# A change to a kernel

A Trainium2 kernel in raw Bass. Each change is traced through the code before it is run; then its result is given, and at the end why.

## The inputs

From the reference program:

~~~python
kernel_name = 'mk_seq_postln_d1_jaxref_r8_41af75'
~~~

The reference program's inputs, by name, type and shape:

~~~text
L0_attn_hidden_states: float32 [8, 512, 128]
L0_attn_W_in: float32 [512, 128]
L0_attn_conv_w: float32 [256, 4]
L0_attn_conv_b: float32 [256]
L0_attn_log_dt: float32 [256]
L0_attn_log_A_real: float32 [256, 8]
L0_attn_A_imag: float32 [256, 8]
L0_attn_C_re: float32 [256, 8]
L0_attn_C_im: float32 [256, 8]
L0_attn_D: float32 [256]
L0_attn_W_out: float32 [128, 256]
L0_ffn_gate_w: float32 [8, 128]
L0_ffn_gate_b: float32 [8]
L0_ffn_expert_bias: float32 [8]
L0_ffn_w1: float32 [8, 128, 512]
L0_ffn_b1: float32 [8, 512]
L0_ffn_w2: float32 [8, 512, 128]
L0_ffn_b2: float32 [8, 128]
~~~

## The kernel

This version passes the check below. Parts that the changes do not touch are left out, as marked.

~~~python
import math
from contextlib import ExitStack
import numpy as np
import concourse.bass as bass
from concourse import mybir
F32 = mybir.dt.float32
I32 = mybir.dt.int32
U32 = mybir.dt.uint32
ALU = mybir.AluOpType
ACT = mybir.ActivationFunctionType
AX = mybir.AxisListType
P = 128
BATCH, SEQ, DM = 8, 512, 128
CHAN, STATES, TAPS = 256, 8, 4
EXPERTS, DFF = 8, 512
TOKENS = BATCH * SEQ
CHUNK = P
CHUNKS = SEQ // CHUNK
TILES = TOKENS // P
PAIRS = TILES // 2
GH = 8
GROUPS = CHAN // GH
LAGS = CHUNKS - 1
SCOLS = LAGS * BATCH
KLEN = CHUNK + 1
KROW = 2 * CHUNK
BLOCKS = TILES + EXPERTS - 1
REGION = TOKENS + P
QUADS = TILES // 4
# ... lines 30 to 32 left out
FCH = DFF // P
# ... lines 34 to 40 left out
X_BANKS, Z_BANKS = (0, 1, 4, 5), (2, 3, 6, 7)
A_BATCH = 4
XPAD = TAPS - 1
EARLY = 14
ROWS_RING, OUT_RING, STAGE_RING, DEEP = 12, 8, 4, 4
X1_RING = 8
def wait_past(engine, semaphore, count):
    if not isinstance(count, int) or count > 0:
        engine.wait_ge(semaphore, count)
def wait_apart(engine, semaphore, count):
# ... lines 51 to 57 stand in the diff
    toeplitz = bass.AP(kext.tensor, 0, [[1, P], [KROW, CHAN], [1, CHUNK]])
# ... lines 59 to 72 stand in the diff
        CR = sb("CR", [P, GROUPS * KLEN])
        TR = sb("TR", [P, T_SLOTS * GH * CHUNK])
        RE = sb("RE", [P, 4096 + 3840])
        RW, EN = RE[:, 0:4096], RE[:, 4096:]
        Btab = BR[:, :].rearrange("p (m r n g) -> p m r n g", m=3, r=2, g=GROUPS)
        Ctab = CR[:, :].rearrange("p (g j) -> p g j", g=GROUPS)
# ... lines 79 to 82 left out
        decay_row = RW[:, 0:2048]
        turns_row = RW[:, 2048:4096]
        decay = RE[:, 0:3 * 2048].rearrange("p (m c) -> p m c", m=LAGS)
        XT = sb("XT", [P, A_BATCH, XPAD + SEQ])
        Win = sb("Win", [P, 2 * CHAN])
# ... lines 88 to 94 stand in the diff
        sm = EN[:, 2048:2816].rearrange("p (i g) -> p i g", i=24)
        smt = EN[:, 3584:3584 + 2 * GROUPS].rearrange("p (i g) -> p i g", i=2)
        quarter = sb("quarter", [P, 1])
        tau = sb("tau", [P, LAGS])
        jrow = EN[:, 2976:2976 + KLEN]
        phase = sb("phase", [P, 1])
        epscol = sb("epscol", [P, 1])
        mask16 = sb("mask16", [P, 2 * GH])
        mask8 = sb("mask8", [P, GH])
        Kx = TR[:, 4096:4096 + 2 * KROW].rearrange("p (j c) -> p j c", j=2)
        dskip = sb("dskip", [P, 2])
        ident = sb("ident", [P, P])
# ... lines 107 to 131 stand in the diff
        pos = late(216, 4 * X1_RING, U32).rearrange("p (s k) -> p s k", s=X1_RING)
        posf = late(44, 4)
        tail = late(48, EXPERTS, I32)
        ebase = late(56, EXPERTS)
        free_row = late(64, EXPERTS)
        total = late(72, EXPERTS)
        brow = late(352, BLOCKS + 1)
        bexpf = late(136, BLOCKS + 1)
        bexp = late(176, BLOCKS + 1, I32)
        cnt = late(80, 4 * EXPERTS).rearrange("p (i e) -> p i e", e=EXPERTS)
# ... lines 142 to 149 stand in the diff
        B2 = CR[:, 0:1024].rearrange("p (e d) -> p e d", e=EXPERTS)
        rows_home = X[:, :, :].rearrange("p c t -> p (c t)")
        XS = rows_home[:, 0:ROWS_RING * ROW].rearrange("p (s c) -> p s c", s=ROWS_RING)
        F = rows_home[:, 2048:2048 + OUT_RING * DM].rearrange("p (s c) -> p s c", s=OUT_RING)
        stage_home = Z[:, :, :].rearrange("p t c -> p (t c)")
# ... lines 155 to 164 stand in the diff
        s_win = sem("w_in_loaded")
        s_cw = sem("conv_loaded")
        s_late = sem("late_weights_loaded")
# ... lines 168 to 173 stand in the diff
        s_wx = sem("conv_weights_ready")
        s_const = sem("constants_ready")
        s_pstep = sem("pool_step")
# ... lines 177 to 197 left out
        s_xb = sem("x_biased")
# ... lines 199 to 212 left out
        s_v = sem("states_ready")
        s_y = sem("group_done")
        s_yc = sem("mixer_output_copied")
# ... lines 216 to 235 stand in the diff
        s_pl = sem("places_step")
        s_oh = sem("one_hot_ready")
        s_cp = sem("counts_ready")
        s_pos = sem("positions_ready")
        s_be2 = sem("block_experts_ready")
        s_sc = [sem(f"rows_dispatched{k}") for k in range(X1_RING)]
        s_rconst = sem("routing_constants_ready")
# ... lines 243 to 248 left out
        s_b1 = sem("first_biases_loaded")
# ... lines 250 to 262 left out
        def block_of(step, behind):
            n = step - behind
            return n if 0 <= n < BLOCKS else None
# ... lines 266 to 276 stand in the diff
        block = ctx.enter_context(nc.Block(no_gpsimd_drain=True))
        @block.sync
        def _(sp):
            sp.dma_start(prm[:, :, :], states).then_inc(s_params, 16)
            sp.dma_start(cw_row[:, :], conv_w.rearrange("t c -> (t c)").unsqueeze(0)).then_inc(s_cw, 16)
            for b in range(2, A_BATCH):
                load_batch(sp, b)
            sp.dma_start(cbias[:, :], conv_b.to_broadcast([P, CHAN])).then_inc(s_cb, 16)
            sp.dma_start(dskip[:, :], d_skip).then_inc(s_late, 16)
            sp.dma_start(gwT[:, :], gate_w_t).then_inc(s_late, 16)
            sp.dma_start(gbias[:, 0, :], gate_b.to_broadcast([P, EXPERTS])).then_inc(s_late, 16)
            sp.dma_start(gbias[:, 1, :], expert_bias.to_broadcast([P, EXPERTS])).then_inc(s_late, 16)
            sp.wait_ge(s_dec, 2)
            sp.dma_start(rows_dram[0, :].rearrange("(n g) -> n g", g=GROUPS), sm[0:64, AR, :]).then_inc(s_rows, 16)
            sp.dma_start(rows_dram[1, :].rearrange("(n g) -> n g", g=GROUPS), sm[0:64, TURNS, :]).then_inc(s_rows, 16)
            sp.wait_ge(s_rows, 32)
            sp.dma_start(decay_row, rows_dram[0:1, :].to_broadcast([P, 2048])).then_inc(s_rowl, 16)
            sp.dma_start(turns_row, rows_dram[1:2, :].to_broadcast([P, 2048])).then_inc(s_rowl, 16)
            for b in range(A_BATCH, BATCH):
                sp.wait_ge(s_a, (b - A_BATCH) * 2 + 2)
                load_batch(sp, b)
            sp.wait_ge(s_kx, 3)
            sp.dma_start(kext.rearrange("(j p) c -> p j c", p=P), Kx[:, :, :]).then_inc(s_kd, 16)
            sp.wait_ge(s_kd, 16)
            def load_toeplitz(r, k):
                group = r * T_SLOTS + k
                if not isinstance(r, int):
                    sp.wait_ge(s_tm, group - (T_SLOTS - 1))
# ... lines 305 to 337 stand in the diff
                sp.dma_start(slots_dram[bass.ds(row, P), :], empty_row).then_inc(s_tails, 16)
            w1_rows = w1.rearrange("e d f -> (e d) f")
            last_row = EXPERTS * REGION + (spare - 1) * P
            def load_slots(n, row):
                slot, turn = n % ROWS_RING, n // ROWS_RING
# ... lines 343 to 345 left out
                sp.dma_start(XS[:, slot, :], slots_dram[bass.ds(row, P), :]).then_inc(s_xs[slot], 16)
            def stage_weights(n, e):
                wait_past(sp, s_up, n - (STAGE_RING - 1))
                sp.dma_start(WS[:, n % STAGE_RING, :], w1_rows[bass.ds(e * P, P), :]).then_inc(s_ws[n % STAGE_RING], 16)
# ... lines 350 to 354 left out
            for k in range(X1_RING):
                sp.wait_ge(s_sc[k], QUADS // X1_RING * 64)
# ... lines 357 to 371 left out
        def _(pool):
            nc.gpsimd.memset(XT[:, :, 0:XPAD], 0.0).then_inc(s_pad, 1)
            nc.gpsimd.iota(jrow[:, :], [[1, KLEN]], base=0, channel_multiplier=0, allow_small_or_imprecise_dtypes=True)
            nc.gpsimd.iota(tau[:, :], [[CHUNK, LAGS]], base=CHUNK - 1, channel_multiplier=-1,
                           allow_small_or_imprecise_dtypes=True)\
# ... lines 377 to 379 left out
            nc.gpsimd.affine_select(out=mask16[:, :], in_=mask16[:, :], compare_op=ALU.is_ge, fill=0.0, base=0,
                                    pattern=[[-GH, 2 * GH]], channel_multiplier=1).then_inc(s_pstep, 1)
            pool.wait_ge(s_pstep, 2)
            nc.gpsimd.affine_select(out=mask16[:, :], in_=mask16[:, :], compare_op=ALU.is_ge, fill=0.0, base=GH - 1,
                                    pattern=[[GH, 2 * GH]], channel_multiplier=-1).then_inc(s_pstep, 1)
            pool.wait_ge(s_pstep, 3)
            nc.gpsimd.tensor_tensor(mask8[:, :], mask16[:, 0:GH], mask16[:, GH:2 * GH], ALU.add).then_inc(s_const, 1)
            nc.gpsimd.memset(Sel, 0.0).then_inc(s_sel0, 1)
            nc.gpsimd.memset(Kx[:, :, :], 0.0).then_inc(s_const, 1)
# ... lines 389 to 392 left out
            nc.gpsimd.affine_select(out=ident[:, :], in_=ident[:, :], compare_op=ALU.is_equal, fill=0.0, base=0,
                                    pattern=[[-1, P]], channel_multiplier=1).then_inc(s_const, 1)
            def group_tables(r, k):
# ... lines 396 to 399 left out
                nc.gpsimd.tensor_tensor(
                    BC[:, k, 0:LAGS, :].rearrange("p m (r n) -> p m r n", r=2),
                    Btab[:, :, :, :, one].rearrange("p m r n g -> p m r (n g)"),
                    falls.unsqueeze(2).to_broadcast([P, LAGS, 2, GH * STATES]), ALU.mult).then_inc(s_bc, 1)
# ... lines 404 to 406 left out
            pool.wait_ge(s_a, PAIRS)
            for k in range(2):
                group_tables(0, k)
            with pool.Fori(1, GROUPS // 2) as r:
# ... lines 411 to 426 stand in the diff
            nc.gpsimd.memset(empty_row[:, TOKEN_COL:TOKEN_COL + 1].bitcast(U32), NO_TOKEN).then_inc(s_rconst, 1)
            nc.gpsimd.memset(x1_tokens[:, :, TOKEN_COL + 1:], 0.0)
# ... lines 429 to 435 stand in the diff
            nc.gpsimd.memset(before, 1.0).then_inc(s_rconst, 1)
# ... lines 437 to 443 stand in the diff
                wait_apart(pool, s_f7, n + 1)
                pool.indirect_dma_start(
                    out_rows, bass.IndirectOffsetOnAxis(XS[:, n % ROWS_RING, TOKEN_COL:TOKEN_COL + 1].bitcast(U32), 0),
                    F[:, slot, :], None, bounds_check=TOKENS - 1, oob_is_err=False).then_inc(s_out[slot], 16)
        @block.scalar
        def _(act):
            act.dma_start(Win[:, :], w_in_t).then_inc(s_win, 16)
# ... lines 451 to 456 left out
            nc.scalar.activation(sm[:, TH, :], sm[:, AR, :], ACT.Tanh, scale=0.5).then_inc(s_tanh, 1)
            act.wait_ge(s_ang, 1)
            nc.scalar.activation(smt[:, :, :], smt[:, :, :], ACT.Sin, scale=TWO_PI).then_inc(s_sin1, 1)
            def c_decay(groups):
                for g in groups:
                    last = nc.scalar.activation(Ctab[:, g, :], jrow[:, :], ACT.Exp, scale=sm[:, AR, g:g + 1])
                last.then_inc(s_ce, 1)
# ... lines 464 to 467 left out
            nc.scalar.activation(sm[:, T4, :], sm[:, T3, :], ACT.Sqrt).then_inc(s_hyp, 1)
            def keep_z(i, k):
                n = i * 4 + k
                act.wait_ge(s_a, n + 1)
                nc.scalar.activation(z_pairs[:, :, k % 2, :, bass.ds(i * 2 + k // 2, 1)].rearrange("p c j b -> p j (c b)"),
                                     bank[Z_BANKS[k]][:, :].rearrange("p (j c) -> p j c", j=2), ACT.Copy).then_inc(s_z, 1)
# ... lines 474 to 509 left out
            act.wait_ge(s_xb, PAIRS - 4)
# ... lines 511 to 514 left out
            act.wait_ge(s_xb, PAIRS)
            silu_x(0, slice(BATCH - 2, BATCH))
            def group_input(r, k):
                g = r * 2 + k
                wait_past(act, s_tm, g - 1)
                nc.scalar.activation(XG[:, k, :, :], X[:, bass.ds(g * GH, GH), :], ACT.Copy).then_inc(s_xg, 1)
            def group_product(r, k):
                g = r * 2 + k
                wait_past(act, s_y, g - 1)
# ... lines 524 to 530 stand in the diff
                group_input(0, k)
            for r in range(1, GROUPS // T_SLOTS):
                silu_x(r, slice(BATCH - 2, BATCH))
            act.wait_ge(s_x, 2 * (GROUPS // T_SLOTS))
            act.wait_ge(s_z, PAIRS)
# ... lines 536 to 545 left out
            with act.Fori(1, GROUPS // 2 - 1) as r:
                groups_and_gate(r)
            for k in range(2):
                group_product(GROUPS // 2 - 1, k)
# ... lines 550 to 588 stand in the diff
                row = act.value_load(tail[0:1, e:e + 1], min_val=0, max_val=EXPERTS * REGION - P)
                act.dma_start(slots_dram[bass.ds(row, P), :], empty_row).then_inc(s_tails, 16)
            def copy_slots(step):
                n = block_of(step, 0)
                if n is not None:
                    act.wait_ge(s_ep, n + 1)
                    wait_past(act, s_up, n - (DEEP - 1))
                    nc.scalar.activation(XsT[:, n % DEEP, :], bank[4 + n % 2][:, 0:P], ACT.Copy).then_inc(s_ext, 1)
# ... lines 597 to 603 left out
            def bias_and_relu(step, experts):
                n = block_of(step, 1)
                if n is not None:
                    slot = n % DEEP
                    act.wait_ge(s_up, n + 1)
                    wait_past(act, s_dn, n - (DEEP - 1))
                    for c in range(FCH):
                        last = nc.scalar.activation(HT[:, slot, c * P:c * P + P], bank[n % 4][:, c * P:c * P + P], ACT.Relu,
                                                    bias=B1[:, bass.ds(experts[n % 4] * FCH + c, 1)])
                    last.then_inc(s_ht, 1)
            act.wait_ge(s_b1, 16)
# ... lines 615 to 623 left out
        def _(dve):
# ... lines 625 to 630 left out
            ts = nc.vector.tensor_scalar
            stt = nc.vector.scalar_tensor_tensor
# ... lines 633 to 650 left out
            def bias(i, k):
# ... lines 652 to 657 left out
            def state_turns(i, step):
                lag = tau[:, LAG_ORDER[i] - 1:LAG_ORDER[i]]
                for half in range(2):
                    row = turns_row[:, half * 1024:half * 1024 + 1024]
# ... lines 662 to 733 left out
            def c_turns(half):
                for g in range(half * 16, half * 16 + 16):
                    last = ts(turnsC[:, g, :], jrow[:, :], sm[:, TURNS, g:g + 1], sm[:, PHI, g:g + 1], ALU.mult, ALU.add)
# ... lines 737 to 766 left out
            bias(2, 0)
            state_turns(1, 3)
            bias(2, 1)
            dve.wait_ge(s_const, 2)
# ... lines 771 to 777 stand in the diff
            state_turns(2, 0)
            state_turns(2, 1)
            bias(2, 2)
            state_turns(2, 2)
            bias(2, 3)
# ... lines 783 to 785 left out
            def states(r, k):
                g = r * 2 + k
                dve.wait_ge(s_s, g + 1)
                wait_past(dve, s_y, g - 1)
# ... lines 790 to 792 left out
            def output(r, k):
                g = r * 2 + k
                group = X[:, bass.ds(g * GH, GH), :].rearrange("p h t -> p (h t)")
                gates = Z[:, bass.ds(g * GH, GH), :].rearrange("p h t -> p (h t)")
                dve.wait_ge(s_zs, r + 1)
# ... lines 798 to 803 stand in the diff
            with dve.Fori(1, GROUPS // 2) as r:
                states(r, 0)
# ... lines 806 to 883 stand in the diff
            done(tt(c(0), free_row, ebase, ALU.subtract))
            done(ts(c(1), c(0), 1.0 / P, (P - 1.0) / P - 0.5 + 0.5 / P, ALU.mult, ALU.add))
            done(ts(c(1), c(1), MAGIC, MAGIC, ALU.add, ALU.subtract))
            done(nc.vector.tensor_tensor_scan(c(2), ones[:, 0:1].to_broadcast([P, EXPERTS]), c(1), 0.0, ALU.mult, ALU.add))
# ... lines 888 to 901 left out
            def residual(n):
# ... lines 903 to 905 left out
                tt(F[:, slot, :], bank[6 + n % 2][:, 0:P], XS[:, n % ROWS_RING, 0:DM], ALU.add).then_inc(s_f1, 1)
            def scale_of(n):
                slot = n % DEEP
                dve.wait_ge(s_f5, n + 1)
                nc.vector.reciprocal(ers[:, slot:slot + 1], esd[:, slot:slot + 1]).then_inc(s_f6, 1)
# ... lines 911 to 915 left out
            def normalize(n):
                slot, deep = n % OUT_RING, n % DEEP
                dve.wait_ge(s_f6, n + 1)
                ts(F[:, slot, :], F[:, slot, :], emv[:, deep, 0:1], ers[:, deep:deep + 1], ALU.subtract, ALU.mult)\
                  .then_inc(s_f7, 1)
# ... lines 921 to 942 left out
        def _(pe):
            mm = nc.tensor.matmul
            def project(i, k):
                n = i * 4 + k
                batch = i * 2 + k // 2
# ... lines 948 to 953 left out
                for j in range(2):
# ... lines 955 to 960 left out
                    last = mm(bank[Z_BANKS[k]][:, j * CHAN:(j + 1) * CHAN], XT[:, slot, at:at + CHUNK], Win[:, CHAN:],
# ... lines 962 to 975 left out
            for q in range(4):
                for strip in range(4):
                    for half in range(2):
                        g = half * 16 + strip * 4 + q
                        last = mm(bank[4 + half][strip * 32:strip * 32 + 32, 0:CHUNK], Sel[:, g, :], Ctab[:, g, 0:CHUNK],
# ... lines 981 to 984 left out
            def mix(r, k):
# ... lines 986 to 992 left out
                for lag in range(LAGS):
                    cols = SCOLS - lag * BATCH
                    last = mm(out_s[:, :, lag * BATCH:], BC[:, k % 2, lag, :], xg[:, :, 0:cols], start=(lag == 0),
                              stop=(lag == LAGS - 1))
                last.then_inc(s_s, 1)
                pe.wait_ge(s_t[k], (r + 1) * 16)
                wait_past(pe, s_yt, g - 1)
                for h in range(GH):
                    at, part = h // 4 * P, h % 4 * TILES
                    last = mm(yt[part:part + TILES, at:at + P], xg[:, h, :], Tring[:, k, h, :], start=True, stop=True)
                last.then_inc(s_tm, 1)
            def finish(r, k):
# ... lines 1005 to 1013 left out
                mm(y[:, 0:GH * TILES].rearrange("p (h t) -> p h t", h=GH)[:, :, BATCH:], BC[:, slot, LAGS, :],
                   V[:, slot, :, :], start=False, stop=True).then_inc(s_y, 1)
            pe.wait_ge(s_z, PAIRS)
            pe.wait_ge(s_kx, 2)
            pe.wait_ge(s_const, 3)
            mix(0, 0)
            for k in range(1, T_SLOTS):
                mix(0, k)
                finish(0, k - 1)
            with pe.Fori(1, GROUPS // T_SLOTS) as r:
# ... lines 1024 to 1092 stand in the diff
                n = block_of(step, 0)
                if n is not None:
                    pe.wait_ge(s_xs[n % ROWS_RING], (n // ROWS_RING + 1) * 16)
                    wait_past(pe, s_ext, n - 1)
                    nc.tensor.transpose(bank[4 + n % 2][:, 0:P], XS[:, n % ROWS_RING, 0:DM], ident[:, :]).then_inc(s_ep, 1)
            def up(step):
                n = block_of(step, 1)
                if n is not None:
# ... lines 1101 to 1104 left out
                    for c in range(FCH):
                        last = mm(bank[n % 4][:, c * P:c * P + P], WS[:, stage, c * P:c * P + P], XsT[:, n % DEEP, :],
                                  start=True, stop=True)
                    last.then_inc(s_up, 1)
            def down(step, experts):
                n = block_of(step, 2)
                if n is not None:
# ... lines 1112 to 1114 left out
                    for c in range(FCH):
                        last = mm(bank[6 + n % 2][:, 0:P], HT[:, n % DEEP, c * P:c * P + P],
                                  W2[:, e, c * DM:(c + 1) * DM].rearrange("p e d -> p (e d)"),
                                  start=(c == 0), stop=(c == FCH - 1))
                    last.then_inc(s_dn, 1)
            experts = ()
            for step in range(BLOCKS + 2):
                transpose_slots(step)
                up(step)
# ... lines 1124 to 1131 stand in the diff
    from concourse import mybir as _mybir
    from concourse.bass_utils import run_bass_kernel_spmd as _run
    a = {name: _np.asarray(value) for name, value in inputs.items()}
    def by_group(x):
        return x.reshape((GH, GROUPS) + x.shape[1:]).swapaxes(0, 1).reshape(x.shape)
    def by_state(x):
        x = x.reshape(GH, GROUPS, STATES).transpose(0, 2, 1).reshape(GH * STATES, GROUPS)
        return _np.concatenate([x, x])
# ... lines 1140 to 1146 stand in the diff
        "conv_b": by_group(a["L0_attn_conv_b"])[None],
        "states": _np.stack([by_state(x) for x in (
# ... lines 1149 to 1155 stand in the diff
        "w1": a["L0_ffn_w1"],
        "b1": a["L0_ffn_b1"].reshape(EXPERTS, FCH, P).transpose(2, 0, 1).reshape(P, EXPERTS * FCH),
        "w2": a["L0_ffn_w2"],
        "b2": a["L0_ffn_b2"],
# ... lines 1160 to 1170 left out
~~~

## The check

Each version is built for the chip and then run in the instruction-level simulator with its race detector on. The run must end, and the outputs must be finite and agree with the reference within bounds. A version can fail by a data race, a semaphore race, a deadlock, NaN or inf, wrong values, a read of memory that it has not written, or a refusal by the build. The simulator fills memory that was never written with NaN and refuses most reads of bytes that still belong to an earlier tile.

## Change 1, to the kernel above

~~~diff
--- before.py
+++ after.py
@@ -51,7 +51,7 @@
     if not isinstance(count, int) or count > 0:
         engine.wait_ge(semaphore, count)
         engine.nop(nofuse=True)
-def build(nc, hidden, hidden_t, w_in_t, conv_w, conv_b, states, d_skip, w_out_t, gate_w_t,
+def build(nc, hidden_t, w_in_t, conv_w, conv_b, states, d_skip, w_out, gate_w_t,
           gate_b, expert_bias, w1, b1, w2, b2, out):
     kext = nc.dram_tensor("kernel_rows", [CHAN, KROW], F32).ap()
     rows_dram = nc.dram_tensor("decay_and_turns", [2, GH * STATES * GROUPS], F32).ap()
@@ -59,14 +59,16 @@
     spare = BLOCKS - TILES
     slots_dram = nc.dram_tensor("dispatched_rows", [EXPERTS * REGION + spare * P, ROW], F32).ap()
     out_rows = out.rearrange("b l d -> (b l) d")
-    hidden_rows = hidden.rearrange("b l d -> (b l) d")
     ctx = ExitStack()
     with ctx:
         def sb(name, shape, dt=F32):
             return ctx.enter_context(nc.sbuf_tensor(name, shape, dt))
         def sem(name):
             return ctx.enter_context(nc.semaphore(name))
-        bank = [ctx.enter_context(nc.psum_tensor(f"bank{i}", [P, 512], F32)) for i in range(8)]
+        banks = ctx.enter_context(nc.psum_tensor("banks", [P, 8 * 512], F32))
+        bank = [banks[:, i * 512:(i + 1) * 512] for i in range(8)]
+        def backwards(i, at, count):
+            return bass.AP(banks[:, :].tensor, i * 512 + at, [[8 * 512, P], [CHUNK, count], [-1, CHUNK]])
         X = sb("X", [P, CHAN, TILES])
         Z = sb("Z", [P, CHAN, TILES])
         BR = sb("BR", [P, 3 * 4096])
@@ -88,7 +90,7 @@
         Wx = sb("Wx", [P, TAPS, CHAN])
         cbias = sb("cbias", [P, CHAN])
         BC = Wx[:, :, :].rearrange("p t c -> p (t c)").rearrange("p (k m c) -> p k m c", k=2, m=4)
-        V = XT[:, 0:2, 0:GH * SCOLS].rearrange("p k (h c) -> p k h c", h=GH)
+        V = Win[:, 0:2 * GH * SCOLS].rearrange("p (k h c) -> p k h c", k=2, h=GH)
         cw_row = TR[0:1, 5120:5120 + TAPS * CHAN]
         one_row = TR[0:1, 6144:6144 + P]
         prm = EN[:, 2816:2976].rearrange("p (i g) -> p i g", i=5)
@@ -107,25 +109,24 @@
         LATE = 2048 + 384
         before = CR[:, LATE:LATE + P]
         ones = CR[:, LATE + P:LATE + 2 * P]
-        WoT = CR[:, LATE + 256:LATE + 512].rearrange("p (j d) -> p j d", j=2)
+        w_out_d = cbias[:, :]
+        centre = sb("centre", [P, DM + EXPERTS])
+        Wo = Wx[:, :, :].rearrange("p t c -> p (t c)")[:, 0:2 * (DM + EXPERTS)].rearrange("p (j c) -> p j c", j=2)
         gwT = sb("gwT", [P, EXPERTS])
-        gbias = sb("gbias", [P, 2, EXPERTS])
+        gbias = sb("gbias", [P, 3, EXPERTS])
         XG = EN[:, 2816:3328].rearrange("p (k h t) -> p k h t", k=2, h=GH)
         YT = EN[:, 3328:3840].rearrange("p (k c) -> p k c", k=2)
-        GT = RW[:, 1024:2048].rearrange("p (k c) -> p k c", k=4)
-        HR = EN[:, 2048:2560].rearrange("p (k c) -> p k c", k=4)
-        X1T = RW[:, 2560:3072].rearrange("p (k c) -> p k c", k=4)
-        R = RW[:, 3072:4096].rearrange("p (s k c) -> p s k c", s=2, k=4)
+        GT = RW[:, 0:2048].rearrange("p (s k c) -> p s k c", s=2, k=4)
+        square = RW[:, 2048:2048 + DM]
         X1 = TR[:, 0:4 * X1_RING * ROW].rearrange("p (s k c) -> p s k c", s=X1_RING, k=4)
         x1_tokens = TR[:, 0:4 * X1_RING * ROW].rearrange("p (t c) -> p t c", c=ROW)
         empty_row = TR[:, 4 * X1_RING * ROW:(4 * X1_RING + 1) * ROW]
-        st = sb("st", [P, 4, 6])
-        mv = sb("mv", [P, 4, 2])
-        sd = sb("sd", [P, 4])
-        rs = sb("rs", [P, 2, 2, 4])
+        ssq = sb("ssq", [P, 2, 4])
+        sd = sb("sd", [P, 2, 4])
+        rs = sb("rs", [P, 2, 4])
         LG = EN[:, 3712:3744].rearrange("p (k e) -> p k e", k=4)
-        top = EN[:, 3744:3776].rearrange("p (k e) -> p k e", k=4)
-        IDX = CR[:, LATE + 512:LATE + 544].bitcast(U32).rearrange("p (j c) -> p j c", c=8)
+        first = EN[:, 3744:3776].rearrange("p (k e) -> p k e", k=4)
+        top = EN[:, 3776:3784].rearrange("p (i k) -> p i k", i=2)
         def late(at, shape, dt=F32):
             view = CR[:, LATE + 768 + at:LATE + 768 + at + shape]
             return view if dt == F32 else view.bitcast(dt)
@@ -142,8 +143,8 @@
         erow = late(256, EXPERTS)
         bstart = late(264, BLOCKS + 1)
         first_row = late(304, BLOCKS + 1, I32)
-        OH = EN[:, 0:32].rearrange("p (k e) -> p k e", e=EXPERTS)
-        place = EN[:, 32:64].rearrange("p (k e) -> p k e", e=EXPERTS)
+        OH = EN[:, 0:64].rearrange("p (s k e) -> p s k e", s=2, e=EXPERTS)
+        place = EN[:, 64:96].rearrange("p (k e) -> p k e", e=EXPERTS)
         bcmp = EN[:, 768:768 + (BLOCKS + 1) * EXPERTS].rearrange("p (b e) -> p b e", e=EXPERTS)
         W2 = BR[:, 4096:8192].rearrange("p (e q) -> p e q", e=EXPERTS)
         B1 = BR[:, 8192:8192 + EXPERTS * FCH]
@@ -155,10 +156,10 @@
         WS = stage_home[:, 0:STAGE_RING * DFF].rearrange("p (s c) -> p s c", s=STAGE_RING)
         HT = stage_home[:, 2048:2048 + DEEP * DFF].rearrange("p (s c) -> p s c", s=DEEP)
         XsT = stage_home[:, 4096:4096 + DEEP * P].rearrange("p (s c) -> p s c", s=DEEP)
-        est = sb("est", [P, DEEP, 6])
-        emv = sb("emv", [P, DEEP, 2])
-        esd = sb("esd", [P, DEEP])
-        ers = sb("ers", [P, DEEP])
+        est = stage_home[:, 4608:4608 + DEEP * 6].rearrange("p (s c) -> p s c", s=DEEP)
+        emv = stage_home[:, 4640:4640 + DEEP * 2].rearrange("p (s c) -> p s c", s=DEEP)
+        esd = stage_home[:, 4648:4648 + DEEP]
+        ers = stage_home[:, 4652:4652 + DEEP]
         x_pairs = X[:, :, :].rearrange("p c (h j b) -> p c h j b", h=2, b=BATCH)
         z_pairs = Z[:, :, :].rearrange("p c (h j b) -> p c h j b", h=2, b=BATCH)
         s_params = sem("params_loaded")
@@ -168,6 +169,11 @@
         s_xt = [sem(f"batch_loaded{k}") for k in range(A_BATCH)]
         s_pad = sem("padding_zeroed")
         s_wo = sem("output_weights_loaded")
+        s_ctr = sem("centring_ready")
+        s_gwp = sem("gate_weights_centred")
+        s_gw = sem("gate_weights_copied")
+        s_wop = sem("output_weights_extended")
+        s_wox = sem("output_weights_copied")
         s_one = sem("ones_ready")
         s_cwb = sem("conv_weights_broadcast")
         s_cb = sem("conv_bias_loaded")
@@ -216,20 +222,12 @@
         s_tp = sem("gated_transposed")
         s_gt = sem("gated_t_copied")
         s_o = sem("mixer_projected")
-        s_hr = [sem(f"residual_loaded{k}") for k in range(4)]
-        s_r = sem("residual_added")
-        s_st = sem("stats_ready")
-        s_mv = sem("moments_ready")
+        s_sq = sem("squares_summed")
         s_sd = sem("deviation_ready")
         s_rs = sem("scale_ready")
-        s_rc = sem("reciprocal_ready")
         s_x1 = sem("x1_ready")
-        s_xp = sem("x1_transposed")
-        s_x1t = sem("x1_t_copied")
-        s_lp = sem("logits_summed")
         s_lg = sem("logits_ready")
         s_top = sem("maxima_ready")
-        s_ix = sem("indices_ready")
         s_empty = sem("spare_blocks_emptied")
         s_tail = sem("tail_rows_ready")
         s_tails = sem("tails_emptied")
@@ -266,11 +264,17 @@
         def table_values(engine, which, n, last):
             return nc.values_load_multi_w_load_instructions(
                 which[0:1, n:n + 4], engines=[engine.engine], min_val=0, max_val=last)[1]
+        def projected(slot, k):
+            at = (k % 2) * (DM + EXPERTS)
+            return bank[2 + slot * 2 + k // 2][:, at:at + DM + EXPERTS]
+        def all_projected(slot, first_col, cols):
+            pair = banks[:, (2 + slot * 2) * 512:(4 + slot * 2) * 512].rearrange("p (b c) -> p b c", b=2)
+            return pair[:, :, 0:2 * (DM + EXPERTS)].rearrange("p b (k c) -> p b k c", k=2)[:, :, :, first_col:first_col + cols]
         def quad_of(step, behind):
             n = step - behind
             if not 0 <= n < QUADS:
                 return None
-            return n, n % 2, n % X1_RING, n // X1_RING
+            return n, n % 2, (n + A_BATCH) % BATCH
         def load_batch(queue, b):
             slot = b % A_BATCH
             queue.dma_start(XT[:, slot, XPAD:], hidden_t[:, b, :]).then_inc(s_xt[slot], 16)
@@ -305,33 +309,28 @@
                 sp.dma_start(Tring[:, k, :, :], toeplitz[:, bass.ds(group * GH, GH), :]).then_inc(s_t[k], 16)
             for k in range(T_SLOTS):
                 load_toeplitz(0, k)
+            sp.wait_ge(s_xb, PAIRS)
+            sp.dma_start(w_out_d, w_out).then_inc(s_wo, 16)
             with sp.Fori(1, GROUPS // T_SLOTS) as r:
                 for k in range(T_SLOTS):
                     load_toeplitz(r, k)
-            def load_residual(r, k):
-                if not isinstance(r, int):
-                    sp.wait_ge(s_r, r)
-                row = (r * CHUNKS + k) * P
-                sp.dma_start(HR[:, k, :], hidden_rows[bass.ds(row, P), :]).then_inc(s_hr[k], 16)
-            sp.wait_ge(s_y, GROUPS)
-            for k in range(4):
-                load_residual(0, k)
-            sp.dma_start(WoT, w_out_t.rearrange("(j p) d -> p j d", p=P)).then_inc(s_wo, 16)
             def load_weights(e):
                 one = bass.ds(e, 1)
                 sp.dma_start(W2[:, one, :].rearrange("p e (c d) -> p (e c) d", c=FCH),
                              w2[one, :, :].rearrange("e (c p) d -> p (e c) d", p=P)).then_inc(s_ew, 16)
                 sp.dma_start(B2[:, one, :].rearrange("p e f -> p (e f)"), b2[one, :].to_broadcast([P, DM]))\
                   .then_inc(s_ew, 16)
+            sp.wait_ge(s_y, GROUPS)
+            sp.dma_start(B1, b1).then_inc(s_b1, 16)
+            load_weights(0)
+            with sp.Fori(1, EXPERTS) as r:
+                load_weights(r)
             sp.wait_ge(s_rconst, 1)
             sp.dma_start(slots_dram[EXPERTS * REGION:, :].rearrange("(n p) c -> p n c", p=P),
                          empty_row.unsqueeze(1).to_broadcast([P, spare, ROW])).then_inc(s_empty, 16)
-            sp.dma_start(B1, b1).then_inc(s_b1, 16)
-            load_weights(0)
-            with sp.Fori(1, QUADS) as r:
-                for k in range(4):
-                    load_residual(r, k)
-                load_weights(r)
+            for n in range(QUADS - A_BATCH):
+                sp.wait_ge(s_o, n * 4 + 4)
+                load_batch(sp, n)
             sp.wait_ge(s_tail, 1)
             for e in range(0, EXPERTS, 2):
                 row = sp.value_load(tail[0:1, e:e + 1], min_val=0, max_val=EXPERTS * REGION - P)
@@ -411,16 +410,16 @@
                 for k in range(2):
                     group_tables(r, k)
             def dispatch(s):
-                at = quad_of(s, 3)
+                at = quad_of(s, 0)
                 if at:
-                    n, slot, ring, turn = at
+                    n, slot, batch = at
                     wait_apart(pool, s_pos, n + 1)
                     wait_apart(pool, s_x1, n + 1)
                     if n == 0:
                         pool.wait_ge(s_rconst, 2)
                     for k in range(4):
-                        pool.indirect_dma_start(slots_dram, bass.IndirectOffsetOnAxis(pos[:, ring, k:k + 1], 0),
-                                                X1[:, ring, k, :], None).then_inc(s_sc[ring], 16)
+                        pool.indirect_dma_start(slots_dram, bass.IndirectOffsetOnAxis(pos[:, batch, k:k + 1], 0),
+                                                X1[:, batch, k, :], None).then_inc(s_sc[batch], 16)
             pool.wait_ge(s_yc, GROUPS)
             nc.gpsimd.memset(empty_row, 0.0).then_inc(s_pstep, 1)
             pool.wait_ge(s_pstep, 5)
@@ -429,7 +428,7 @@
             nc.gpsimd.iota(x1_tokens[:, :, TOKEN_COL].bitcast(U32), [[P, TILES]], base=0, channel_multiplier=1)\
               .then_inc(s_rconst, 1)
             nc.gpsimd.memset(ones, 1.0)
-            nc.gpsimd.iota(erow, [[1, EXPERTS]], base=0, channel_multiplier=0, allow_small_or_imprecise_dtypes=True)
+            nc.gpsimd.iota(erow, [[-1, EXPERTS]], base=EXPERTS, channel_multiplier=0, allow_small_or_imprecise_dtypes=True)
             nc.gpsimd.iota(ebase, [[REGION, EXPERTS]], base=0, channel_multiplier=0, allow_small_or_imprecise_dtypes=True)
             nc.gpsimd.iota(free_row, [[REGION, EXPERTS]], base=0, channel_multiplier=0, allow_small_or_imprecise_dtypes=True)
             nc.gpsimd.iota(brow, [[1, BLOCKS + 1]], base=0, channel_multiplier=0, allow_small_or_imprecise_dtypes=True)
@@ -437,7 +436,7 @@
             pool.wait_ge(s_rconst, 3)
             nc.gpsimd.affine_select(out=before, in_=before, compare_op=ALU.is_gt, fill=0.0, base=0, pattern=[[1, P]],
                                     channel_multiplier=-1).then_inc(s_rconst, 1)
-            for s in range(QUADS + 3):
+            for s in range(QUADS):
                 dispatch(s)
             for n in range(BLOCKS):
                 slot = n % OUT_RING
@@ -524,7 +523,7 @@
                 nc.scalar.activation(BC[:, k, LAGS, :], Ctab[:, bass.ds(g, 1), 1:KLEN].rearrange("p g j -> p (g j)"),
                                      ACT.Copy).then_inc(s_cc, 1)
                 act.wait_ge(s_tm, g + 1)
-                later_first = bass.AP(bank[k][:, :].tensor, CHUNK - 1, [[512, P], [CHUNK, 2], [-1, CHUNK]])
+                later_first = backwards(k, CHUNK - 1, 2)
                 nc.scalar.activation(YT[:, k, :].rearrange("p (j u) -> p j u", j=2), later_first, ACT.Copy).then_inc(s_yt, 1)
             act.wait_ge(s_x, GROUPS // T_SLOTS + 1)
             for k in range(2):
@@ -550,39 +549,34 @@
             def copy_gated(s):
                 at = quad_of(s, 0)
                 if at:
-                    n, slot, ring, turn = at
+                    n, slot, batch = at
+                    wait_past(act, s_o, n * 4 - 4)
                     for j in range(2):
                         act.wait_ge(s_tp, n * 4 + (j * 2 + 2))
-                        wait_past(act, s_o, n * 4 + (j * 2 - 2))
-                        nc.scalar.activation(GT[:, j * 2:j * 2 + 2, :].rearrange("p k c -> p (k c)"), bank[j][:, :],
+                        nc.scalar.activation(GT[:, slot, j * 2:j * 2 + 2, :].rearrange("p k c -> p (k c)"), bank[j],
                                              ACT.Copy).then_inc(s_gt, 1)
+            def squares(s):
+                at = quad_of(s, 1)
+                if at:
+                    n, slot, batch = at
+                    wait_past(act, s_rs, n - 1)
+                    for k in range(4):
+                        act.wait_ge(s_o, n * 4 + (k // 2 * 2 + 2))
+                        wait_past(act, s_sq, n * 4 + k)
+                        nc.scalar.activation(square, projected(slot, k)[:, 0:DM], ACT.Square,
+                                             accum_out=ssq[:, slot, k:k + 1]).then_inc(s_sq, 1)
             def deviation(s):
                 at = quad_of(s, 1)
                 if at:
-                    n, slot, ring, turn = at
-                    act.wait_ge(s_mv, n + 1)
-                    nc.scalar.activation(sd[:, :], mv[:, :, 1], ACT.Sqrt, bias=epscol[:, :]).then_inc(s_sd, 1)
-            def normalize(s):
-                at = quad_of(s, 1)
-                if at:
-                    n, slot, ring, turn = at
-                    act.wait_ge(s_rs, n + 1)
-                    for k in range(4):
-                        last = nc.scalar.activation(X1[:, ring, k, 0:DM], R[:, slot, k, :], ACT.Identity,
-                                                    scale=rs[:, slot, 0, k:k + 1], bias=rs[:, slot, 1, k:k + 1])
-                    last.then_inc(s_x1, 1)
-            def copy_x1(s):
-                at = quad_of(s, 2)
-                if at:
-                    n, slot, ring, turn = at
-                    act.wait_ge(s_xp, n + 1)
-                    nc.scalar.activation(X1T.rearrange("p k c -> p (k c)"), bank[3][:, :], ACT.Copy).then_inc(s_x1t, 1)
+                    n, slot, batch = at
+                    act.wait_ge(s_sq, n * 4 + 4)
+                    nc.scalar.activation(sd[:, slot, :], ssq[:, slot, :], ACT.Sqrt, scale=1.0 / DM, bias=epscol[:, :])\
+                      .then_inc(s_sd, 1)
             act.wait_ge(s_yc, GROUPS)
-            for s in range(QUADS + 3):
+            for s in range(QUADS + 1):
                 copy_gated(s)
-                copy_x1(s)
+                squares(s)
                 deviation(s)
-                normalize(s)
             act.wait_ge(s_rconst, 1)
             act.wait_ge(s_tail, 1)
             for e in range(1, EXPERTS, 2):
@@ -771,7 +765,7 @@
             dve.wait_ge(s_late, 64)
             dve.wait_ge(s_kp, 1)
             for j in range(2):
-                nc.vector.tensor_copy(Kx[:, j, 0:CHUNK], bass.AP(bank[4 + j][:, :].tensor, CHUNK - 1, [[512, P], [-1, CHUNK]]))\
+                nc.vector.tensor_copy(Kx[:, j:j + 1, 0:CHUNK], backwards(4 + j, CHUNK - 1, 1))\
                   .then_inc(s_kx, 1)
             dve.wait_ge(s_kx, 2)
             tt(Kx[:, :, CHUNK - 1], Kx[:, :, CHUNK - 1], dskip[:, :], ALU.add).then_inc(s_kx, 1)
@@ -798,6 +792,10 @@
                 dve.wait_ge(s_y, g + 1)
                 tt(group, bank[4 + k][:, 0:GH * TILES], gates, ALU.mult).then_inc(s_yc, 1)
             dve.wait_ge(s_a, PAIRS)
+            dve.wait_ge(s_const, 3)
+            dve.wait_ge(s_late, 64)
+            ts(centre[:, 0:DM], ident[:, :], 1.0 / DM, None, ALU.subtract).then_inc(s_ctr, 1)
+            tt(gbias[:, 2, :], gbias[:, 0, :], gbias[:, 1, :], ALU.add).then_inc(s_ctr, 1)
             states(0, 0)
             states(0, 1)
             output(0, 0)
@@ -806,78 +804,72 @@
                 output(r - 1, 1)
                 states(r, 1)
                 output(r, 0)
+            dve.wait_ge(s_gwp, 1)
+            nc.vector.tensor_copy(centre[:, DM:], bank[2][:, 0:EXPERTS]).then_inc(s_gw, 1)
             output(GROUPS // 2 - 1, 1)
-            def norm(s):
-                at = quad_of(s, 1)
-                if at:
-                    n, slot, ring, turn = at
-                    dve.wait_ge(s_o, n * 4 + 4)
-                    for k in range(4):
-                        dve.wait_ge(s_hr[k], (n + 1) * 16)
-                    wait_past(dve, s_x1, n - 1)
-                    tt(R[:, slot, :, :].rearrange("p k c -> p (k c)"), bank[2][:, :], HR.rearrange("p k c -> p (k c)"),
-                       ALU.add).then_inc(s_r, 1)
-                    dve.wait_ge(s_r, n + 1)
-                    for k in range(4):
-                        last = nc.vector.bn_stats(st[:, k, :], R[:, slot, k, :])
-                    last.then_inc(s_st, 1)
-                    wait_apart(dve, s_st, n + 1)
-                    for k in range(4):
-                        last = nc.vector.bn_aggr(mv[:, k, :], st[:, k, :])
-                    last.then_inc(s_mv, 1)
+            dve.wait_ge(s_wop, 1)
+            nc.vector.tensor_copy(Wo.rearrange("p j c -> p (j c)"), bank[3][:, 0:2 * (DM + EXPERTS)])\
+              .then_inc(s_wox, 1)
             def scale(s):
                 at = quad_of(s, 1)
                 if at:
-                    n, slot, ring, turn = at
+                    n, slot, batch = at
                     dve.wait_ge(s_sd, n + 1)
-                    nc.vector.reciprocal(rs[:, slot, 0, :], sd[:, :]).then_inc(s_rc, 1)
-                    dve.wait_ge(s_rc, n + 1)
-                    stt(rs[:, slot, 1, :], mv[:, :, 0], -1.0, rs[:, slot, 0, :], ALU.mult, ALU.mult).then_inc(s_rs, 1)
+                    nc.vector.reciprocal(rs[:, slot, :], sd[:, slot, :]).then_inc(s_rs, 1)
+            def each_expert(a):
+                return a.unsqueeze(2).to_broadcast([P, 4, EXPERTS])
             def choose(s):
+                at = quad_of(s, 1)
+                if at:
+                    n, slot, batch = at
+                    dve.wait_ge(s_o, n * 4 + 4)
+                    dve.wait_ge(s_rs, n + 1)
+                    tt(LG.rearrange("p (b k) e -> p b k e", b=2), all_projected(slot, DM, EXPERTS),
+                       rs[:, slot, :].rearrange("p (b k) -> p b k", b=2).unsqueeze(3).to_broadcast([P, 2, 2, EXPERTS]),
+                       ALU.mult).then_inc(s_lg, 1)
+                    dve.wait_ge(s_lg, n * 2 + 1)
+                    tt(LG, LG, gbias[:, 2, :].unsqueeze(1).to_broadcast([P, 4, EXPERTS]), ALU.add).then_inc(s_lg, 1)
+                    dve.wait_ge(s_lg, n * 2 + 2)
+                    nc.vector.tensor_reduce(top[:, 0, :], LG, AX.X, ALU.max).then_inc(s_top, 1)
+                    dve.wait_ge(s_top, n * 4 + 1)
+                    tt(first, LG, each_expert(top[:, 0, :]), ALU.is_equal).then_inc(s_top, 1)
+                    dve.wait_ge(s_top, n * 4 + 2)
+                    tt(first, first, erow.unsqueeze(1).to_broadcast([P, 4, EXPERTS]), ALU.mult).then_inc(s_top, 1)
+                    dve.wait_ge(s_top, n * 4 + 3)
+                    nc.vector.tensor_reduce(top[:, 1, :], first, AX.X, ALU.max).then_inc(s_top, 1)
+                    dve.wait_ge(s_top, n * 4 + 4)
+                    tt(OH[:, slot, :, :], first, each_expert(top[:, 1, :]), ALU.is_equal).then_inc(s_oh, 1)
+            def normalize_quad(s):
+                at = quad_of(s, 1)
+                if at:
+                    n, slot, batch = at
+                    tt(X1[:, batch, :, 0:DM].rearrange("p (b k) c -> p b k c", b=2), all_projected(slot, 0, DM),
+                       rs[:, slot, :].rearrange("p (b k) -> p b k", b=2).unsqueeze(3).to_broadcast([P, 2, 2, DM]),
+                       ALU.mult).then_inc(s_x1, 1)
+            def places(s):
                 at = quad_of(s, 2)
                 if at:
-                    n, slot, ring, turn = at
-                    dve.wait_ge(s_lp, n + 1)
-                    tt(LG[:, :, :], bank[4][:, 0:32].rearrange("p (k e) -> p k e", k=4),
-                       gbias[:, 0, :].unsqueeze(1).to_broadcast([P, 4, EXPERTS]), ALU.add).then_inc(s_lg, 1)
-                    dve.wait_ge(s_lg, n * 2 + 1)
-                    tt(LG[:, :, :], LG[:, :, :], gbias[:, 1, :].unsqueeze(1).to_broadcast([P, 4, EXPERTS]), ALU.add)\
-                      .then_inc(s_lg, 1)
-                    wait_apart(dve, s_lg, n * 2 + 2)
-                    for k in range(4):
-                        last = nc.vector.max(top[:, k, :], LG[:, k, :])
-                    last.then_inc(s_top, 1)
-                    wait_apart(dve, s_top, n + 1)
-                    for k in range(4):
-                        last = nc.vector.max_index(IDX[:, k, :], top[:, k, :], LG[:, k, :])
-                    last.then_inc(s_ix, 1)
-                    dve.wait_ge(s_ix, n + 1)
-                    tt(OH, IDX[:, :, 0].unsqueeze(2).to_broadcast([P, 4, EXPERTS]),
-                       erow.unsqueeze(1).to_broadcast([P, 4, EXPERTS]), ALU.is_equal).then_inc(s_oh, 1)
-            def places(s):
-                at = quad_of(s, 3)
-                if at:
-                    n, slot, ring, turn = at
+                    n, slot, batch = at
                     dve.wait_ge(s_cp, n + 1)
-                    counted = bank[5][:, 0:32].rearrange("p (k e) -> p k e", k=4)
+                    wait_past(dve, s_pl, n * 5)
+                    counted = bank[6 + slot][:, 0:32].rearrange("p (k e) -> p k e", k=4)
                     tt(place, counted, free_row.unsqueeze(1).to_broadcast([P, 4, EXPERTS]), ALU.add).then_inc(s_pl, 1)
-                    nc.vector.tensor_reduce(total, bank[6][:, 0:32].rearrange("p (k e) -> p e k", k=4), AX.X, ALU.add)\
+                    nc.vector.tensor_reduce(total, bank[6 + slot][:, 32:64].rearrange("p (k e) -> p e k", k=4), AX.X, ALU.add)\
                       .then_inc(s_pl, 1)
                     dve.wait_ge(s_pl, n * 5 + 2)
-                    tt(place, place, OH, ALU.mult).then_inc(s_pl, 1)
+                    tt(place, place, OH[:, slot, :, :], ALU.mult).then_inc(s_pl, 1)
                     tt(free_row, free_row, total, ALU.add).then_inc(s_pl, 1)
                     dve.wait_ge(s_pl, n * 5 + 4)
                     nc.vector.tensor_reduce(posf, place, AX.X, ALU.add).then_inc(s_pl, 1)
                     dve.wait_ge(s_pl, n * 5 + 5)
-                    nc.vector.tensor_copy(pos[:, ring, :], posf).then_inc(s_pos, 1)
+                    nc.vector.tensor_copy(pos[:, batch, :], posf).then_inc(s_pos, 1)
             dve.wait_ge(s_yc, GROUPS)
-            for s in range(QUADS + 3):
-                norm(s)
+            dve.wait_ge(s_rconst, 4)
+            for s in range(QUADS + 2):
+                scale(s)
+                choose(s)
+                normalize_quad(s)
                 places(s)
-                scale(s)
-                if s == 2:
-                    dve.wait_ge(s_rconst, 4)
-                choose(s)
             dve.wait_ge(s_pl, QUADS * 5)
             c = lambda i: cnt[:, i, :]
             nc.vector.tensor_copy(tail, free_row).then_inc(s_tail, 1)
@@ -1024,69 +1016,62 @@
                 for k in range(T_SLOTS):
                     mix(r, k)
                     finish(r, k - 1)
+            pe.wait_ge(s_ctr, 2)
+            pe.wait_ge(s_late, 64)
+            mm(bank[2][:, 0:EXPERTS], centre[:, 0:DM], gwT[:, :], start=True, stop=True).then_inc(s_gwp, 1)
             finish(GROUPS // T_SLOTS - 1, T_SLOTS - 1)
-            pe.wait_ge(s_late, 64)
+            pe.wait_ge(s_gw, 1)
+            pe.wait_ge(s_wo, 16)
+            for j in range(2):
+                last = mm(bank[3][:, j * (DM + EXPERTS):(j + 1) * (DM + EXPERTS)], w_out_d[:, j * P:j * P + P], centre[:, :],
+                          start=True, stop=True)
+            last.then_inc(s_wop, 1)
             pe.wait_ge(s_yc, GROUPS)
             def transpose_gated(s):
                 at = quad_of(s, 0)
                 if at:
-                    n, slot, ring, turn = at
+                    n, slot, batch = at
                     for k in range(4):
                         wait_past(pe, s_gt, n * 2 + (k // 2 - 1))
                         for j in range(2):
                             at = (k % 2) * 256 + j * P
-                            last = nc.tensor.transpose(bank[k // 2][:, at:at + P], X[:, j * P:j * P + P, n + k * BATCH],
+                            last = nc.tensor.transpose(bank[k // 2][:, at:at + P], X[:, j * P:j * P + P, batch + k * BATCH],
                                                        ident[:, :])
                         last.then_inc(s_tp, 1)
             def output_projection(s):
                 at = quad_of(s, 1)
                 if at:
-                    n, slot, ring, turn = at
-                    wait_past(pe, s_r, n)
-                    if isinstance(n, int) and n == 0:
-                        pe.wait_ge(s_wo, 16)
+                    n, slot, batch = at
+                    wait_past(pe, s_x1, n - 1)
+                    wait_past(pe, s_sq, (n - 1) * 4)
+                    pe.wait_ge(s_wox, 1)
+                    pe.wait_ge(s_xt[batch % A_BATCH], 32 + 16 * (batch < A_BATCH))
                     for k in range(4):
                         pe.wait_ge(s_gt, n * 2 + (k // 2 + 1))
+                        at = XPAD + k * CHUNK
+                        mm(projected(slot, k), XT[:, batch % A_BATCH, at:at + CHUNK], centre[:, :], start=True, stop=False)
                         for j in range(2):
-                            last = mm(bank[2][:, k * DM:k * DM + DM], GT[:, k, j * P:j * P + P], WoT[:, j, :],
-                                      start=(j == 0), stop=(j == 1))
+                            last = mm(projected(slot, k), GT[:, slot, k, j * P:j * P + P], Wo[:, j, :], start=False,
+                                      stop=(j == 1))
                         last.then_inc(s_o, 1)
-            def transpose_x1(s):
+            def count(s):
                 at = quad_of(s, 2)
                 if at:
-                    n, slot, ring, turn = at
-                    pe.wait_ge(s_x1, n + 1)
-                    wait_past(pe, s_x1t, n)
-                    for k in range(4):
-                        last = nc.tensor.transpose(bank[3][:, k * P:k * P + P], X1[:, ring, k, 0:DM], ident[:, :])
-                    last.then_inc(s_xp, 1)
-            def logits(s):
-                at = quad_of(s, 2)
-                if at:
-                    n, slot, ring, turn = at
-                    pe.wait_ge(s_x1t, n + 1)
-                    wait_past(pe, s_lg, n * 2)
-                    for k in range(4):
-                        last = mm(bank[4][:, k * EXPERTS:(k + 1) * EXPERTS], X1T[:, k, :], gwT[:, :], start=True, stop=True)
-                    last.then_inc(s_lp, 1)
-            def count(s):
-                at = quad_of(s, 3)
-                if at:
-                    n, slot, ring, turn = at
+                    n, slot, batch = at
                     pe.wait_ge(s_oh, n + 1)
-                    if isinstance(n, int) and n == 0:
-                        pe.wait_ge(s_rconst, 4)
+                    wait_past(pe, s_pl, (n - 1) * 5)
                     flat = lambda a: a.rearrange("p k e -> p (k e)")
-                    mm(bank[5][:, 0:32], before[:, :], flat(OH), start=True, stop=False)
+                    hot = OH[:, slot, :, :]
+                    counted = bank[6 + slot]
+                    mm(counted[:, 0:32], before[:, :], flat(hot), start=True, stop=False)
                     for m in range(1, 4):
-                        mm(bank[5][:, m * EXPERTS:32], ones[:, :], flat(OH[:, 0:4 - m, :]), start=False, stop=(m == 3))
-                    mm(bank[6][:, 0:32], ones[:, :], flat(OH), start=True, stop=True).then_inc(s_cp, 1)
-            for s in range(QUADS + 3):
+                        mm(counted[:, m * EXPERTS:32], ones[:, :], flat(hot[:, 0:4 - m, :]), start=False, stop=(m == 3))
+                    mm(counted[:, 32:64], ones[:, :], flat(hot), start=True, stop=True).then_inc(s_cp, 1)
+            pe.wait_ge(s_rconst, 4)
+            for s in range(QUADS + 2):
                 output_projection(s)
+                transpose_gated(s)
                 count(s)
-                transpose_gated(s)
-                transpose_x1(s)
-                logits(s)
             pe.wait_ge(s_ew, 32 * EXPERTS)
             pe.wait_ge(s_be2, 1)
             def transpose_slots(step):
@@ -1124,8 +1109,8 @@
                 if step % 4 == 2 and step - 2 < BLOCKS:
                     experts = table_values(pe, bexp, step - 2, EXPERTS - 1)
                 down(step, experts)
-_ORDER = ("hidden", "hidden_t", "w_in_t", "conv_w", "conv_b", "states", "d_skip",
-          "w_out_t", "gate_w_t", "gate_b", "expert_bias", "w1", "b1", "w2", "b2")
+_ORDER = ("hidden_t", "w_in_t", "conv_w", "conv_b", "states", "d_skip",
+          "w_out", "gate_w_t", "gate_b", "expert_bias", "w1", "b1", "w2", "b2")
 def kernel(**inputs):
     import numpy as _np
     import concourse.bacc as _bacc
@@ -1140,7 +1125,6 @@
     hidden = a["L0_attn_hidden_states"]
     w_in = a["L0_attn_W_in"]
     laid = {
-        "hidden": hidden,
         "hidden_t": hidden.transpose(2, 0, 1),
         "w_in_t": _np.concatenate([by_group(w_in[:CHAN]), by_group(w_in[CHAN:])]).T,
         "conv_w": by_group(a["L0_attn_conv_w"]).T,
@@ -1149,7 +1133,7 @@
             _np.broadcast_to(a["L0_attn_log_dt"][:, None], (CHAN, STATES)), a["L0_attn_log_A_real"],
             a["L0_attn_A_imag"], a["L0_attn_C_re"], a["L0_attn_C_im"])], axis=1),
         "d_skip": by_group(a["L0_attn_D"]).reshape(2, P).T,
-        "w_out_t": by_group(a["L0_attn_W_out"].T),
+        "w_out": by_group(a["L0_attn_W_out"].T).T,
         "gate_w_t": a["L0_ffn_gate_w"].T,
         "gate_b": a["L0_ffn_gate_b"][None],
         "expert_bias": a["L0_ffn_expert_bias"][None],
~~~

### Trace

1. Hunks in order.
- `build`: `hidden` dropped, `w_out_t` becomes `w_out`; one PSUM tensor `banks` [P, 4096], `bank[i]` are slices; helper `backwards`.
- `V` moves from `XT` to `Win[:, 0:384]`.
- Layout: `w_out_d` aliases `cbias`, new `centre` [P,136], `Wo` aliases `Wx` (as `BC` does), `gbias` 3 rows, `GT` = RW[0:2048], `square`, `ssq`, `sd`, `rs`, `first`, `top`; `OH` two slots, `place` moved; `est/emv/esd/ers` move into Z at 4608..4656.
- Semaphores: s_ctr, s_gwp, s_gw, s_wop, s_wox, s_sq added; residual, stats and x1-transpose ones removed.
- `projected` (banks 2..5), `all_projected`, `quad_of` returns batch = (n+4)%8.
- SP: `w_out` load after s_xb, expert weights earlier, `XT` reload of batches 0..3.
- Pool: dispatch by batch, `erow` = 8..1.
- ACT: `copy_gated`, `squares`, `deviation`.
- DVE: `centre`, `gbias[:,2]`, copies from banks 2 and 3, `scale`, `choose`, `normalize_quad`, `places`.
- PE: setup matmuls into banks 2 and 3, new `output_projection`, `count` into bank 6+slot. Host layout of `w_out`.

2. `backwards(k, 127, 2)`: partition step 4096 is one row of `banks`, offset k*512+127, later steps 128 and -1 stay inside bank k. With count 1 it matches `Kx[:, j:j+1, 0:CHUNK]`. Legal and equal to the old addresses.

3. Arithmetic. `centre[:,0:128]` = I - 1/128 = C, symmetric. Bank 2 gets C·gwT, copied to `centre[:, DM:]`. `w_out_d` is [d, c]; lhsT.T @ centre gives [c, 136] = W^T·[C | C·gw]. `projected` = hidden·centre + gated·Wo, so columns 0:128 are the centred residual and 128:136 its logits. Sqrt(ssq/128 + eps), reciprocal, multiply: the layer norm and the logits. `first` = equal·erow; max picks the lowest index, value at least 1, so `OH` has one hot per row. Values are consistent.

4. PSUM groups. `projected(slot,k)` for k=0,1 share a bank at 0:136 and 136:272, but group k=0 finishes before k=1 starts; the Trainium skill, PSUM — Partial Sum Buffer, says `first_mm` clears bits, not data. The same holds for `counted[:, 32:64]` after the 0:32 group.

5. Setup bank 2 and 3. The bank 2 matmul follows the last `finish(r, k-1)` on PE. Which banks `out_s` uses in the mixing phase (lines 986 to 992) is left out, as are the waits of `finish`; no verdict rests on it. DVE copy waits s_gwp, PE then waits s_gw; bank 3 copy waits s_wop. `Wo` overwrites `BC`: DVE waits s_wop, incremented by a matmul issued after the last `finish`, and matmuls complete in order. Pool's `BC` writes were consumed by those matmuls.

6. `w_out` into `cbias`: SP waits `s_xb, PAIRS`, the last bias. Read waits s_wo 16. `V` in `Win`: DVE waits `s_a, PAIRS` before `states`.

7. `XT` reload. n=0..3: waits s_o ≥ 4n+4, meaning quad n (batch n+4, slot n) has finished its matmuls. s_xt[slot] goes 16, 32, 48; PE waits 32 for batches 4..7 and 48 for 0..3. Quad 4 needs the reload gated on quad 0 only: no cycle.

8. ACT `copy_gated` n=2 writes `GT` slot 0 after s_o ≥ 4, quad 0 done. PE transposes into bank k//2 wait s_gt ≥ 2n + k//2 - 1: n=1, k=0 needs 1, k=2 needs 2, the earlier copies of that bank. Closed.

9. PE overwrite of projection slot, n=2, banks 2,3: waits s_x1 ≥ 1 (normalize of quad 0) and s_sq ≥ 4. `choose` quad 0's read of those banks completed before DVE passed s_lg ≥ 1, ahead of normalize. `squares` k=0,1 wait s_o ≥ 4n+2, so bank k//2 is fully written before ACT reads. DVE reads after s_rs ≥ n+1, which follows s_sd, which follows s_sq ≥ 4n+4: no ACT/DVE overlap on a bank.

10. `ssq`, `sd`, `rs`. `squares` n waits s_rs ≥ n-1, covering deviation and reciprocal of quad n-2. `square` rewrites wait s_sq ≥ 4n+k. `rs` slot rewrite at n+2: is normalize(n) done? `scale(n+2)` waits s_sd ≥ n+3, behind projection n+2, which waited s_x1 ≥ n+1. Closed by that chain.

11. `LG`, `first`, `top` are single buffers on DVE. `choose(n+1)` writes `LG` after s_o ≥ 4n+8; the last read of `LG` in choose(n) is covered by the s_top ≥ 4n+2 wait. The last instruction of choose(n), `tt(OH..., first, each_expert(top[:,1,:]))`, increments s_oh. The next write of `first` is in choose(n+1), step n+2. Is there a wait on it? DVE order: step n+1: choose(n), normalize(n), places(n-1); step n+2: scale(n+1), choose(n+1), ..., places(n). places(n) waits s_cp ≥ n+1, which implies s_oh ≥ n+1, but it comes after choose(n+1). Through PE: choose(n+1) waits s_o ≥ 4n+8, projection(n+1) in PE step n+2, which comes before count(n) and waits s_x1 ≥ n (normalize n-1, earlier than choose n). So the write of `first` has no semaphore chain from the s_oh instruction itself; it does follow waits on later DVE instructions (s_rs, s_lg, s_top, and s_pl). The Trainium skill, PSUM — Partial Sum Buffer, calls the VectorE queue strict FIFO, and the hazard is write-after-read with several waited instructions between. In the old code `IDX` was covered via s_cp before its rewrite. A later DVE instruction's completion was waited on first, so on the machine the read is over; closed by `dve.wait_ge(s_top, n*4+1)`.

12. `OH` slot rewrite, choose(n+2) in step n+3: places(n), step n+2, waited s_cp ≥ n+1, so PE's reads are done. Its read `place*OH` is covered by s_pl ≥ 5n+4.

13. `count` n=2 writes bank 6 after s_pl ≥ 5, places(0) done. `places` waits s_pl ≥ 5n before rewriting `place`, `total`. `posf` rewrite in places(n+1) versus the `pos` copy of places(n): same pattern as step 11, with s_pl waits between. Final s_pl = 40 matches `QUADS*5`.

14. Phase entry. First `GT` write follows `s_yc, GROUPS`. `X1`: token columns by iota are tile t = batch*4+k, rows batch*512+k*128, matching ring index = batch; DVE writes after s_rconst ≥ 4. Each s_sc gets 64. Banks 4,5 and 6,7 first written after PE's `s_yc, GROUPS`. `gbias[:,2]` is covered through s_ctr 2, PE, s_gwp. W2/B1/B2 loads follow `s_y, GROUPS`; the expert loop 1..7 equals the old count, s_ew 256.

15. Deadlock and exit. PE step s: projection(s-1) needs s_gt from ACT step s-1, available; count(s-2) needs choose(s-2), which needs projection(s-2) and ACT step s-1. No cycle. Expert transposes into bank 4 follow s_be2, after DVE's s_pl ≥ 40; normalize(7) reads banks 4,5 before places(6) and (7), whose completions were waited on. `est..ers` in Z are used after s_yc.

16. No certain fault appears. The riskiest accesses are the setup matmuls into banks 2 and 3, ordered against hidden mixing code, and the same-engine rewrite of `first`, closed by the s_top wait. A pass is forecast, with a race the likeliest alternative.

Verdict before the run: it passes the check (chance of passing: 62 in 100).

### Result

The version passed the check. It also gave the right result on a Trainium2 chip.

## Why change 1 passed

A near version failed with a data race:

~~~text
PsumBankConflict: PSUM bank conflict (core 0): Activation READ(banks) and the earlier PE WRITE(banks) both use PSUM bank 4, partitions 0-31, and nothing orders them: the earlier instruction is PE instruction #829 and engine Activation is only synchronized with PE instructions through #826.
Prior Instruction I-6884 :  PE Matmult out=[dt.float32@banks_set+2184:[[4096, 128], [1, 136]]] in=[dt.float32@Wx_set+136:[[1024, 128], [1, 136]], dt.float32@RE_set+1408:[[7936, 128], [1, 128]]] start_tensor_calc=False stop_tensor_calc=True tile_size=(128, 128) tile_position=(0, 0)  update:S[mixer_projected]++1
[cut]
~~~

From that version to this one:

~~~diff
--- before.py
+++ after.py
@@ -562,5 +562,5 @@
                     wait_past(act, s_rs, n - 1)
                     for k in range(4):
-                        act.wait_ge(s_o, n * 4 + k + 1)
+                        act.wait_ge(s_o, n * 4 + (k // 2 * 2 + 2))
                         wait_past(act, s_sq, n * 4 + k)
                         nc.scalar.activation(square, projected(slot, k)[:, 0:DM], ACT.Square,
~~~

The change packs two projection results into one PSUM bank: `projected(slot, k)` puts k=0,1 in bank `2 + slot * 2` and k=2,3 in the next, at columns 0:136 and 136:272. ACT's `squares` can reach them while PE is still projecting, so a read must wait until both groups of the bank are written. `act.wait_ge(s_o, n * 4 + (k // 2 * 2 + 2))` does that: k=0,1 wait for 4n+2, k=2,3 for 4n+4.

The near version waited `n * 4 + k + 1`, so the wait for k=0 covered only its own group. The message shows this: the unordered PE write is at `banks_set+2184` = 4·512 + 136, that is bank 4, slot 1, k=1, and it carries the `mixer_projected` increment. ACT is synchronized through #826 and the write is #829: three matmuls, one k group. The read is `squares` at k=0 of the last quad, n=7, waiting 29 where 30 is needed. For every earlier quad, `copy_gated(s)` runs first on ACT and waits for transposes that PE issues after that quad's projection; at the last quad `copy_gated` has nothing left to do.

The rule comes from the Trainium skill, PSUM — Partial Sum Buffer: two engines on one bank and quadrant collide even at disjoint columns, so the guard goes by bank. The message agrees. The kernel before the change had no such ACT read; DVE read bank 2 after `dve.wait_ge(s_o, n * 4 + 4)`. The near version on a chip: not run.

The trace in hindsight. Step 9 decided it: "`squares` k=0,1 wait s_o ≥ 4n+2, so bank k//2 is fully written before ACT reads", though step 16 did not rank that read as riskiest.

Step 9's "passed s_lg ≥ 1" holds; step 15's "normalize(7) reads banks 4,5 before places(6) and (7)" holds. 

Step 5 left open what the left-out lines of `mix` and `finish` do with banks 2 and 3; the race detector raised nothing there. Steps 11 and 13 closed the rewrites of `first` and `posf` by VectorE queue order plus waits on later instructions; the detector accepted both. Step 14's `s_ew` 256 holds: 8 experts × 32.

To carry over. When a change packs several matmul results into one PSUM bank and ScalarE or VectorE reads them as they finish, check that the reader's wait count covers the last matmul into that bank, not only the one that wrote the columns read.
